# A change to a kernel

A Trainium2 kernel in raw Bass. Each change is traced through the code before it is run; then its result is given, and at the end why.

## The inputs

From the reference program:

~~~python
kernel_name = 'mk_decoder_preln_d1_seqx_r4_fae1e5'
~~~

The reference program's inputs, by name, type and shape:

~~~text
x: float32 [2, 1024, 256]
ctx_768: float32 [2, 154, 192]
L0_attn_Wq: float32 [256, 256]
L0_attn_bq: float32 [256]
L0_attn_Wk: float32 [256, 256]
L0_attn_bk: float32 [256]
L0_attn_Wv: float32 [256, 256]
L0_attn_bv: float32 [256]
L0_attn_Wo: float32 [256, 256]
L0_attn_bo: float32 [256]
L0_xattn_w_q: float32 [256, 1024]
L0_xattn_w_k: float32 [192, 1024]
L0_xattn_w_v: float32 [192, 1024]
L0_xattn_w_o: float32 [1024, 256]
L0_xattn_b_o: float32 [256]
L0_ffn_w_router: float32 [16, 256]
L0_ffn_gate_up_proj: float32 [16, 256, 1024]
L0_ffn_down_proj: float32 [16, 512, 256]
L0_ffn_w_gate: float32 [512, 256]
L0_ffn_w_up: float32 [512, 256]
L0_ffn_w_down: float32 [256, 512]
~~~

## The kernel

This version passes the check below. Parts that the changes do not touch are left out, as marked.

~~~python
from contextlib import ExitStack
import numpy as np
import concourse.bass as bass
from concourse import mybir
F32 = mybir.dt.float32
BF16 = mybir.dt.bfloat16
U32 = mybir.dt.uint32
I32 = mybir.dt.int32
ALU = mybir.AluOpType
ACT = mybir.ActivationFunctionType
AX = mybir.AxisListType
P = 128
B, S, C = 2, 1024, 256
CB = 4
CT = CB * P
NCH = B * S // CT
FC = C // P
NBLK = B * S // P
EPS = 1e-5
NEG = -1.0e30
H, HD = 16, 16
GH = 4
NG = B * H // GH
VW = 32
SELF_SCALE = HD ** -0.5
Q_PART = (0, 0, 0, 1, 1, 2)
K_PART = (0, 1, 2, 0, 1, 0)
NPROD = len(Q_PART)
RUNS = ((0, 3), (3, 2), (5, 1))
KROWS = NPROD * HD
KROWS_M = KROWS + 3
QB = S // P
STEPS = [(qc, kb) for qc in range(S // CT) for kb in [*range(qc * CB, (qc + 1) * CB), *range(qc * CB)]]
NST = len(STEPS)
UNITS = [(h, qb) for h in range(GH) for qb in (0,1,2,3,4,5,6,7)]
NU = len(UNITS)
UNITS_AT = {2: 4, 3: 4, 4: 4, 5: 4, 6: 4, 7: 4, 8: 4, 9: 4}
UNIT_STEPS = list(UNITS_AT)
assert sum(UNITS_AT.values()) == NU
SPLIT_STEP = UNIT_STEPS[-1] + 1
TURN_STEP = (CB + 1, 1)
TURNS = NU + 3
P_SLOTS, S_SLOTS = 8, 3
XH, XD = 16, 64
SK, CD = 154, 192
CK = CD // 2
PAIRS = XH // 2
PK = 2 * SK
KC = 103
NKC = 3
XI = XH * XD
XSCALE = XD ** -0.5
XU = PAIRS * CB
T_LAG, PV_LAG = 3, 5
E, F = 16, 512
FF = F // P
WS = 4
NT = 32
def bcast_rows(v):
    return v.rearrange("(o n) -> o n", o=1).to_broadcast((P, v.shape[0]))
def build(nc, x, ctxT, wq, bq, wk, bk, wv, bv, wo, bo, wqx, wkx, wvx, wox, box, wr, wgu, wdn, wsg, wsu, wsd, out):
    parts_d = nc.dram_tensor("qk_parts", (3, 2, B, C, S), BF16, kind="Internal").ap()
    vx_d = nc.dram_tensor("cross_values", (B, SK, XI), F32, kind="Internal").ap()
    xg_d = nc.dram_tensor("expert_rows_in", (NT * P, C), F32, kind="Internal").ap()
    yg_d = nc.dram_tensor("expert_rows_out", (NT * P, C), F32, kind="Internal").ap()
    with ExitStack() as ctx:
        def sb(name, shape, dt=F32, where=ctx):
            return where.enter_context(nc.sbuf_tensor(name, shape, dt))
        def sem(name):
            return ctx.enter_context(nc.semaphore(name))
        x_all = sb("x_all", [P, NBLK, C])
        ident = sb("ident", [P, P])
        identb = sb("identb", [P, P], BF16)
        maskq = sb("maskq", [P, P], BF16)
        maskk = sb("maskk", [P, P], BF16)
        before = sb("before", [P, P], BF16)
        onesb = sb("onesb", [P, P], BF16)
        xn_all = sb("xn_all", [P, NBLK, C])
        stats = sb("stats", [P, CB, 6])
        mv = sb("mv", [P, CB, 2])
# ... lines 81 to 87 left out
        wr_s = sb("wr_s", [P, FC, E])
        zeros = sb("zeros", [P, C])
        with ExitStack() as attn:
            y_tok = sb("y_tok", [P, NG // 2, QB, 2 * GH * HD], F32, attn)
# ... lines 92 to 128 left out
                xnT_all = sb("xnT_all", [P, FC, B * S], F32, late)
                wsg_s = sb("wsg_s", [P, FC, F], F32, late)
                wsu_s = sb("wsu_s", [P, FC, F], F32, late)
                wsd_s = sb("wsd_s", [P, FF, C], F32, late)
        with ExitStack() as moe:
            sgl = sb("sgl", [P, CT], F32, moe)
            shT = sb("shT", [P, FF, CT], F32, moe)
            lg_all = sb("lg_all", [P, NBLK, E], F32, moe)
            mx = sb("mx", [P, NBLK], F32, moe)
            emx = sb("emx", [P, NBLK], F32, moe)
            score = sb("score", [P, NBLK], F32, moe)
            em99 = sb("em99", [P, E], F32, moe)
            cand = sb("cand", [P, NBLK, E], F32, moe)
            pick = sb("pick", [P, NBLK], F32, moe)
            onehot = sb("onehot", [P, NBLK, E], F32, moe)
            onehotb = sb("onehotb", [P, NBLK, E], BF16, moe)
            steps128 = sb("steps128", [P, NBLK], F32, moe)
            over = sb("over", [P, E, NBLK], F32, moe)
            tiles = sb("tiles", [P, E], F32, moe)
            ones_e = sb("ones_e", [P, E], F32, moe)
            ends = sb("ends", [P, E], F32, moe)
            base_t = sb("base", [P, E], F32, moe)
            posf = sb("posf", [P, NBLK], F32, moe)
            pos = sb("pos", [P, NBLK], U32, moe)
            tno = sb("tno", [1, NT], F32, moe)
            passed = sb("passed", [1, NT, E], F32, moe)
            eotf = sb("eotf", [1, NT], F32, moe)
            eot = sb("eot", [1, NT], I32, moe)
            act_s = [sb(f"act{s}", [P, FF, P], F32, moe) for s in range(2)]
            hT = [sb(f"hT{s}", [P, FF, P], F32, moe) for s in range(2)]
            yo = [sb(f"yo{s}", [P, C], F32, moe) for s in range(2)]
            xgT = [sb(f"xgT{s}", [P, FC, P], F32, moe) for s in range(2)]
            xg = [sb(f"xg{s}", [P, C], F32, moe) for s in range(WS)]
            wgu_s = [sb(f"wgu{s}", [P, FC, 2 * F], F32, moe) for s in range(WS)]
            wdn_s = [sb(f"wdn{s}", [P, FF, C], F32, moe) for s in range(WS)]
        ps = ctx.enter_context(nc.psum_tensor("ps", [P, 8, 512], F32))
        passed_wait = {e: sem(f"passed_{e}") for e in ("dve", "pool", "pe")}
        def wait_apart(eng, name, which, value):
            eng.wait_ge(which, value)
            eng.sem_inc(passed_wait[name], 1)
        class Use:
            def __init__(self, n, slot):
                self.n, self.slot = n, slot
        def use_before(j):
            return Use(j, j % 2)
        def units_of(k):
            first = sum(n for kk, n in UNITS_AT.items() if kk < k)
            return range(first, first + UNITS_AT[k])
        def use_of(g, s, what, u=0, last=False):
            before_out = units_of(TURN_STEP[0])[-1] + 1
            j = {"unit": u + (u >= before_out), "out0": before_out, "max": NU + 1, "out1": NU + 2}[what]
            if last:
                j = {"out0": 0, "out1": 1}[what]
            return Use(g * TURNS + (NU + 1 + j), (NU + 1 + s * TURNS + j) % 2)
        MT_ALL = NU + 1 + (NG - 1) * TURNS + 2 + 2
        class Chain:
            def __init__(self, eng, name):
                self.eng, self.sem, self.base, self.n = eng, sem(name), 0, 0
            def add(self, ins):
                ins.then_inc(self.sem, 1)
                self.n += 1
            def wait(self):
                self.eng.wait_ge(self.sem, self.base + self.n)
            def wait_apart(self, name):
                wait_apart(self.eng, name, self.sem, self.base + self.n)
            def turn(self, i, per):
                self.start, self.per = self.base + self.n, per
                self.base, self.n = i * per + self.start, 0
            def turned(self, turns):
                assert self.n == self.per, (self.n, self.per)
                self.base, self.n = self.start + turns * self.per, 0
# ... lines 200 to 202 left out
        in_cross, in_shared = sem("in_cross"), sem("in_shared")
        zero_rows = sem("zero_rows")
        kx_ready, kx_act, kx_dve = sem("kx_ready"), sem("kx_act"), sem("kx_dve")
        vc_ready, vc_act, vc_dve, vc_out = sem("vc_ready"), sem("vc_act"), sem("vc_dve"), sem("vc_out")
        var_ready, rstd_ready, xn_ready = sem("var_ready"), sem("rstd_ready"), sem("xn_ready")
        t1_ready, xnT_ready = sem("t1_ready"), sem("xnT_ready")
        qk_ready, qk_taken, hi_ready, v_ready, v_taken = sem("qk_ready"), sem("qk_taken"), sem("hi_ready"), sem("v_ready"), sem("v_taken")
        qf_free, mid_ready, lo_ready = sem("qf_free"), sem("mid_ready"), sem("lo_ready")
        hi_out, mid_out, lo_out = sem("hi_out"), sem("mid_out"), sem("lo_out")
        bo_added = sem("bo_added")
        q_in = [sem(f"stack_in{s}") for s in range(2)]
        vp_ready = [sem(f"vp_ready{s}") for s in range(2)]
        shift_in = [sem(f"shift_in{s}") for s in range(2)]
        m_ready, m_taken = sem("m_ready"), sem("m_taken")
        shift_ready = sem("shift_ready")
        s_ready, p_ready, pv_done, o_copied = sem("s_ready"), sem("p_ready"), sem("pv_done"), sem("o_copied")
        ty_ready, yT_ready, wo_done, xn2_ready, box_added = sem("ty_ready"), sem("yT_ready"), sem("wo_done"), sem("xn2_ready"), sem("box_added")
        t2_ready, xnT2_ready = sem("t2_ready"), sem("xnT2_ready")
        vx_free, vx_in = sem("vx_free"), sem("vx_in")
        t3_ready, xnT3_ready = sem("t3_ready"), sem("xnT3_ready")
        var2_ready, rstd2_ready = sem("var2_ready"), sem("rstd2_ready")
        qx_ready, qx_taken = sem("qx_ready"), sem("qx_taken")
        sx_ready, mx_ready, ex_ready, px_ready = sem("sx_ready"), sem("mx_ready"), sem("ex_ready"), sem("px_ready")
        tx_ready, tx_act, tx_dve = sem("tx_ready"), sem("tx_act"), sem("tx_dve")
        ox_ready, ox_act, ox_dve = sem("ox_ready"), sem("ox_act"), sem("ox_dve")
        wox_done, x2_ready, xn3_ready, lg_ready = sem("wox_done"), sem("x2_ready"), sem("xn3_ready"), sem("lg_ready")
        mxl_ready, exp_ready, oh_ready, rank_ready, tno_ready = sem("mxl_ready"), sem("exp_ready"), sem("oh_ready"), sem("rank_ready"), sem("tno_ready")
        xs_ready, pos_ready, eot_ready, scattered = sem("xs_ready"), sem("pos_ready"), sem("eot_ready"), sem("scattered")
        gs_ready, us_ready, gs_silu, hs_ready, us_taken, ds_ready, ds_taken = (sem(n) for n in ("gs_ready", "us_ready", "gs_silu", "hs_ready", "us_taken", "ds_ready", "ds_taken"))
        w_in = [sem(f"w_in{s}") for s in range(WS)]
        xg_in = [sem(f"xg_in{s}") for s in range(WS)]
        te_ready, xgT_ready, ge_ready, ue_ready, silu_ready, he_ready, de_ready, yo_ready = (sem(n) for n in ("te_ready", "xgT_ready", "ge_ready", "ue_ready", "silu_ready", "he_ready", "de_ready", "yo_ready"))
        yo_out = [sem(f"yo_out{s}") for s in range(2)]
        gathered = [sem(f"gathered{n}") for n in range(4)]
        out_ready, stored = sem("out_ready"), sem("stored")
        block = ctx.enter_context(nc.Block())
        @block.sync
        def _(sp):
            def rows(w):
                return w.rearrange("(t p) n -> p t n", p=P)
            def load_context_and_weights():
                sp.dma_start(ctx_s[:], ctxT.rearrange("(t p) n -> p t n", p=CK)).then_inc(in_ctx, 16)
                sp.dma_start(wkx_s[:], wkx.rearrange("(t p) n -> p t n", p=CK)).then_inc(in_ctx, 16)
                sp.dma_start(wvx_s[:], wvx.rearrange("(t p) n -> p t n", p=CK)).then_inc(in_ctx, 16)
                sp.dma_start(x_all[:], x.rearrange("b (k p) c -> p (b k) c", p=P)).then_inc(in_x, 16)
                for n, w in enumerate((wq, wk, wv)):
                    sp.dma_start(wqkv[:, :, n, :], rows(w)).then_inc(in_qkv, 16)
                for n, b_ in enumerate((bq, bk)):
                    sp.dma_start(bqk[:, 2 * n:2 * n + 2], b_.rearrange("(t p) -> p t", p=P), allow_slow_non_contiguous=True).then_inc(in_qkv, 16)
                sp.dma_start(bv_s[:], bcast_rows(bv)).then_inc(in_qkv, 16)
                sp.dma_start(bo_s[:], bcast_rows(bo)).then_inc(in_rest, 16)
                sp.dma_start(box_s[:], bcast_rows(box)).then_inc(in_rest, 16)
                sp.dma_start(wo_s[:], rows(wo)).then_inc(in_rest, 16)
                sp.dma_start(wr_s[:], rows(wr)).then_inc(in_rest, 16)
                sp.wait_ge(ready_zero, 1)
                for t in range(NT):
                    sp.dma_start(xg_d[t * P:(t + 1) * P, :], zeros[:]).then_inc(zero_rows, 16)
            def store_parts(b, cc):
                c = b * 2 + cc
                for j, (ready, done) in enumerate(((hi_ready, hi_out), (mid_ready, mid_out), (lo_ready, lo_out))):
                    for qk in range(2):
                        dst = parts_d[j, qk, bass.ds(b, 1), :, bass.ds(cc * CT, CT)].rearrange("o (m p) t -> p (o m) t", p=P)
                        if qk == 0:
                            sp.wait_ge(ready, c + 1)
                        sp.dma_start(dst, qp[:, j, 2 * qk:2 * qk + 2, :]).then_inc(done, 16)
            def load_stacks(g, s):
                for part, st, qk in ((Q_PART, qst, 0), (K_PART, kst, 1)):
                    for j, n in RUNS:
                        if qk == 0:
                            src = parts_d[part[j]:part[j] + 1, qk].to_broadcast((n, B, C, S))
                        else:
                            src = parts_d[part[j]:part[j] + n, qk]
                        src = src.rearrange("a b (g d h) t -> a (b g) d (h t)", h=GH, d=HD)[:, bass.ds(g, 1)]
                        sp.dma_start(st[s][HD * j:HD * (j + n), :, :].rearrange("p h t -> p (h t)"),
                                     src.rearrange("a o d n -> a (o d) n")).then_inc(q_in[s], 16)
            def load_shift(g, s):
                sp.wait_ge(shift_ready, g + 1)
                for j in range(3):
                    sp.dma_start(qst[s][KROWS + j:KROWS + j + 1, :, :].rearrange("o h (b q) -> o (h b) q", q=P),
                                 nmp[:, j, :]).then_inc(shift_in[s], 16)
            load_context_and_weights()
            sp.wait_ge(vc_act, 4)
            sp.wait_ge(vc_dve, 4)
            sp.dma_start(vx_d.rearrange("b (k p) n -> p b k n", p=SK // 2), vtmp[:]).then_inc(vc_out, 16)
            sp.sem_inc(hi_out, 32)
            sp.sem_inc(mid_out, 32)
# ... lines 289 to 313 left out
            sp.wait_ge(vc_out, 16)
            with sp.Fori(0, B) as b:
                sp.wait_ge(vx_free, b + 1)
                src = vx_d[bass.ds(b, 1)].rearrange("o k (m h d) -> (o k) m h d", m=PAIRS, h=2)
                r = 2 * KC - SK
                for rows_, c, h, k0 in (((0, KC), 0, 0, 0), ((0, SK - KC), 1, 0, KC), ((SK - KC, KC), 1, 1, 0),
                                        ((0, SK - r), 2, 1, r)):
                    n = rows_[1] - rows_[0]
                    sp.dma_start(vx[rows_[0]:rows_[1], :, c, XD * h:XD * h + XD], src[k0:k0 + n, :, h, :]).then_inc(vx_in, 16)
                del r
            sp.wait_ge(eot_ready, 1)
            sp.wait_ge(scattered, 16 * NBLK)
            def load_tile(t, s):
                e = sp.value_load(eot[0:1, bass.ds(t, 1)], min_val=0, max_val=E - 1)
                row = sp.snap(t)
                sp.dma_start(xg[s][:], xg_d.rearrange("(t p) c -> t p c", p=P)[bass.ds(row, 1)].rearrange("o p c -> (o p) c")).then_inc(xg_in[s], 16)
                sp.dma_start(wgu_s[s][:], wgu[bass.ds(e, 1)].rearrange("o (t p) n -> p (o t) n", p=P)).then_inc(w_in[s], 16)
                sp.dma_start(wdn_s[s][:], wdn[bass.ds(e, 1)].rearrange("o (t p) n -> p (o t) n", p=P)).then_inc(w_in[s], 16)
            for s in range(WS):
                load_tile(s, s)
            with sp.Fori(1, NT // WS) as i:
                for s in range(WS):
                    sp.wait_ge(de_ready, i * WS + (s + 1 - WS))
                    load_tile(i * WS + s, s)
            for n in range(4):
                sp.wait_ge(out_ready, n + 1)
                sp.dma_start(out.rearrange("b (k p) c -> p (b k) c", p=P)[:, 4 * n:4 * n + 4, :], x_all[:, 4 * n:4 * n + 4, :]).then_inc(stored, 16)
            sp.wait_ge(stored, 64)
        @block.gpsimd
        def _(pool):
            chain = Chain(pool, "pool_chain")
            def do(ins):
                chain.add(ins)
                chain.wait()
            def tri(t, op, fill, base=0):
                return pool.affine_select(out=t[:], in_=t[:], compare_op=op, fill=fill, base=base,
                                          pattern=[[-1, P]], channel_multiplier=1)
            def powers(ready, done, turn):
                wait_apart(pool, "pool", ready, turn + 1)
                do(pool.tensor_scalar(vpe[:], mv[:, :, 1], EPS, None, ALU.add))
                pool.tensor_tensor(rstd[:], vpe[:], mhalf[:], ALU.pow).then_inc(done, 1)
            do(pool.memset(zeros[:], 0.0))
            pool.sem_inc(ready_zero, 1)
            do(pool.memset(ident[:], 0.0))
            do(tri(ident, ALU.not_equal, 1.0))
            do(pool.memset(identb[:], 0.0))
            do(tri(identb, ALU.not_equal, 1.0))
            pool.sem_inc(ready_const, 1)
            do(pool.memset(kx[:], 0.0))
            pool.sem_inc(ready_zero, 1)
            do(pool.memset(mhalf[:], -0.5))
            with pool.Fori(0, NCH) as c:
                chain.turn(c, 1)
                powers(var_ready, rstd_ready, c)
            chain.turned(NCH)
            do(pool.memset(maskq[:], 0.0))
            do(tri(maskq, ALU.is_ge, NEG))
            do(pool.memset(maskk[:], NEG))
            do(tri(maskk, ALU.is_gt, 0.0))
            do(pool.memset(before[:], 0.0))
            do(tri(before, ALU.is_ge, 1.0))
# ... lines 375 to 384 left out
            for k in range(NBLK):
                ins = pool.tensor_tensor(x_all[:, k, :], x_all[:, k, :], bo_s[:], ALU.add)
                chain.add(ins)
            chain.wait()
            pool.sem_inc(bo_added, 1)
            def copy_values(g, s):
                src = v_all[:].rearrange("p b g k n -> p (b g) k n")[:, bass.ds(g, 1)].rearrange("p o k (h d) -> p (o k) h d", h=GH)
                pool.tensor_copy(vp[s][:, :, :, 0:HD], src).then_inc(vp_ready[s], 1)
            pool.wait_ge(v_taken, NCH + 1)
            copy_values(0, 0)
            copy_values(1, 1)
            with pool.Fori(1, NG // 2) as i:
                for s in range(2):
                    pool.wait_ge(pv_done, i * (2 * NST) + ((s - 1) * NST + 2))
                    copy_values(i * 2 + s, s)
            pool.wait_ge(o_copied, 2 * NG + 1)
            do(pool.memset(px[:], 0.0))
            pool.sem_inc(vx_free, 1)
            for c in range(NCH):
                powers(var2_ready, rstd2_ready, c)
                pool.wait_ge(xn2_ready, c + 1)
                for k in range(c * CB, c * CB + CB):
                    chain.add(pool.tensor_tensor(x_all[:, k, :], x_all[:, k, :], box_s[:], ALU.add))
                chain.wait()
                pool.sem_inc(box_added, 1)
            with pool.Fori(0, NCH) as c:
                chain.turn(c, 1)
                powers(var2_ready, rstd2_ready, c + NCH)
            chain.turned(NCH)
            pool.wait_ge(ox_act, NCH * PAIRS // 2)
            pool.wait_ge(ox_dve, NCH * PAIRS // 2)
            do(pool.iota(em99[:], [[1, E]], base=-99, channel_multiplier=0, allow_small_or_imprecise_dtypes=True))
            do(pool.iota(steps128[:], [[P, NBLK]], base=0, channel_multiplier=0, allow_small_or_imprecise_dtypes=True))
            do(pool.iota(tno[:], [[1, NT]], base=0, channel_multiplier=0, allow_small_or_imprecise_dtypes=True))
            do(pool.memset(ones_e[:], 1.0))
            pool.sem_inc(tno_ready, 1)
            pool.wait_ge(zero_rows, 16 * NT)
            pool.wait_ge(pos_ready, 1)
            for k in range(NBLK):
                pool.wait_ge(xs_ready, k + 1)
                pool.indirect_dma_start(out=xg_d, out_offset=bass.IndirectOffsetOnAxis(ap=pos[:, k:k + 1], axis=0),
                                        in_=xn_all[:, k, :], in_offset=None).then_inc(scattered, 16)
            pool.wait_ge(scattered, 16 * NBLK)
            for s in range(2):
                pool.wait_ge(yo_out[s], 16 * (NT // 2 + 1))
            for k in range(NBLK):
                pool.indirect_dma_start(out=xn_all[:, k, :], out_offset=None, in_=yg_d,
                                        in_offset=bass.IndirectOffsetOnAxis(ap=pos[:, k:k + 1], axis=0)).then_inc(gathered[k // 4], 16)
        @block.scalar
        def _(act):
            act.sem_inc(p_ready, S_SLOTS)
            act.sem_inc(qk_taken, 1)
            act.wait_ge(ready_zero, 2)
            for m in range(PAIRS):
                act.wait_ge(kx_ready, m + 1)
                act.copy(kx[0:XD, :, m, 0:SK], ps[0:XD, m % 4, 0:B * SK].rearrange("p (b k) -> p b k", b=B)).then_inc(kx_act, 1)
            for n in range(0, 8, 2):
                act.wait_ge(vc_ready, n + 1)
                act.copy(vtmp[:, n // 4, n // 2 % 2, 0:512], ps[0:SK // 2, 4 + n % 4, :]).then_inc(vc_act, 1)
            act.wait_ge(in_qkv, 96)
            act.wait_ge(vc_out, 16)
            with act.Fori(0, NCH) as c:
                act.wait_ge(t1_ready, c + 1)
                act.copy(xnT[:], ps[:, 0:2, :]).then_inc(xnT_ready, 1)
                act.wait_ge(qf_free, c + 1)
                act.wait_ge(hi_out, c * 32 + 32)
                for n in range(4):
                    act.wait_ge(qk_ready, c * 4 + (n + 1))
                    act.activation(qf[:, n, :], ps[:, 2 + n, :], ACT.Identity, bias=bqk[:, n:n + 1])
                    ins = act.activation(qp[:, 0, n, :], ps[:, 2 + n, :], ACT.Identity, bias=bqk[:, n:n + 1])
                ins.then_inc(hi_ready, 1)
                act.wait_ge(hi_ready, c + 1)
                act.sem_inc(qk_taken, 1)
            def exps(g, k):
                qc, kb = STEPS[k]
                n = (qc + 1) * CT - max(qc * CT, kb * P)
                act.wait_ge(pv_done, g * NST + (k + 1))
                for h in range(GH):
                    v = k * GH + h
                    act.wait_ge(s_ready, g * (NST * GH) + (v + 1))
                    act.activation(probs[:, v % P_SLOTS, 0:n], ps[:, 4 + v % S_SLOTS, 0:n], ACT.Exp, scale=SELF_SCALE).then_inc(p_ready, 1)
# ... lines 466 to 468 left out
            def copy_output(g, qc):
                act.wait_ge(pv_done, g * NST + ((CB, NST)[qc] + 2))
                act.copy(osb[:, qc, :], ps[:, 7, :]).then_inc(o_copied, 1)
            def steps_from_2(g):
                for k in range(2, NST):
                    exps(g, k)
                    if k == CB:
                        copy_output(g, 0)
# ... lines 477 to 510 left out
                        act.wait_ge(mx_ready, c * XU + (u + 1))
                        for h in range(2):
                            ins = act.activation(px[:, u % 4, SK * h:SK * h + SK], ps[:, (0, 1, 4, 5)[u % 4], SK * h:SK * h + SK], ACT.Exp,
                                                 bias=nmx[:, u % 4, h:h + 1], accum_out=smx[:, u % 4, h:h + 1])
                        ins.then_inc(ex_ready, 1)
                    w = u - PV_LAG - 1
                    if w % CB == CB - 1 and w > 0 and w // CB % 2 == 0 and w // CB < PAIRS:
                        act.wait_ge(ox_ready, c * PAIRS + (w // CB + 1))
                        act.copy(qT[:, w // CB, :], ps[:, 2, :]).then_inc(ox_act, 1)
            def copy_turned(c):
                act.wait_ge(t3_ready, c + 1)
                act.copy(xnT_all[:, :, c * CT:(c + 1) * CT], ps[:, 4 + c % 2 * 2:6 + c % 2 * 2, :]).then_inc(xnT3_ready, 1)
            def silu_shared(c):
                for m in range(FF):
                    act.wait_ge(gs_ready, c * FF + (m + 1))
                    act.wait_ge(hs_ready, c * FF + (m + 1))
                    act.activation(sgl[:], ps[:, 2, :], ACT.Silu).then_inc(gs_silu, 1)
            for c in range(NCH - 1):
                copy_turned(c)
            silu_shared(0)
            copy_turned(NCH - 1)
            silu_shared(1)
            act.wait_ge(mxl_ready, 1)
            act.activation(emx[:], mx[:], ACT.Exp, scale=-1.0).then_inc(exp_ready, 1)
            with act.Fori(2, NCH) as c:
                silu_shared(c)
            for s in range(2):
                act.sem_inc(yo_out[s], 16)
            def put_rows(t, s, i1):
                act.wait_ge(de_ready, t + 1)
                act.wait_ge(yo_out[s], i1 * 16)
                act.copy(yo[s][:], ps[:, 6 + s, 0:C]).then_inc(yo_ready, 1)
                dst = yg_d.rearrange("(t p) c -> t p c", p=P)[bass.ds(t, 1)].rearrange("o p c -> (o p) c")
                act.wait_ge(yo_ready, t + 1)
                act.dma_start(dst, yo[s][:]).then_inc(yo_out[s], 16)
            def silu(t, s):
                act.wait_ge(ge_ready, t + 1)
                act.activation(act_s[s][:], ps[:, 2 + 2 * s, :].rearrange("p (f q) -> p f q", f=FF), ACT.Silu).then_inc(silu_ready, 1)
            silu(0, 0)
            with act.Fori(0, NT // 2 - 1) as i:
                silu(i * 2 + 1, 1)
                put_rows(i * 2, 0, i + 1)
                silu(i * 2 + 2, 0)
                put_rows(i * 2 + 1, 1, i + 1)
            silu(NT - 1, 1)
            put_rows(NT - 2, 0, NT // 2)
            put_rows(NT - 1, 1, NT // 2)
        @block.tensor
        def _(pe):
            def mm(out_, lhsT, rhs, start, stop):
                return pe.matmul(out_, lhsT, rhs, start=start, stop=stop, skip_group_check=True)
            pe.wait_ge(in_ctx, 48)
            for m in range(PAIRS):
                if m >= 4:
                    pe.wait_ge(kx_act, m - 3)
                    pe.wait_ge(kx_dve, m - 3)
                for t in range(2):
# ... lines 568 to 577 left out
            def turn_rows(src, bank, done):
                for k in range(CB):
                    for f in range(FC):
                        ins = pe.transpose(ps[:, bank + f, k * P:(k + 1) * P], src(k, f), ident[:])
                ins.then_inc(done, 1)
# ... lines 583 to 588 left out
            for c in range(NCH):
                pe.wait_ge(xn_ready, c + 1)
                turn_rows(lambda k, f: xn_all[:, c * CB + k, f * P:(f + 1) * P], 0, t1_ready)
                pe.wait_ge(xnT_ready, c + 1)
                pe.wait_ge(qk_taken, c + 1)
# ... lines 594 to 602 left out
            def max_unit(use, s, u):
                h, qb = UNITS[u]
                keys = (qb + 1) * P
                slot = 2 * use.slot
                pe.wait_ge(m_taken, use.n + 1)
                lhsT = qst[s][0:KROWS, h, qb * P:(qb + 1) * P]
                for k0 in range(0, keys, 512):
                    n = min(512, keys - k0)
                    mm(ps[:, slot + k0 // 512, 0:n], lhsT, kst[s][0:KROWS, h, k0:k0 + n], True, False)
                d = qb * P
                mm(ps[:, slot + d // 512, d % 512:d % 512 + P], identb[:], maskq[:], False, True).then_inc(m_ready, 1)
            def turn_max(use):
                pe.wait_ge(m_taken, use.n + 2)
                pe.transpose(ps[:, 2 * use.slot, 0:P], nmax[:], ident[:]).then_inc(m_ready, 1)
            def turn_output(use, g, qc):
                pe.wait_ge(o_copied, g * 2 + (qc + 2))
                pe.wait_ge(m_taken, use.n + 1)
                for k in range(CB):
                    ins = pe.transpose(ps[:, 2 * use.slot, k * P:(k + 1) * P], osb[:, qc, k * P:(k + 1) * P], ident[:])
                ins.then_inc(m_ready, 1)
# ... lines 623 to 636 left out
            def values(g, s, k):
                qc, kb = STEPS[k]
                q0 = max(qc * CT, kb * P)
                n = (qc + 1) * CT - q0
                if k in (0, CB):
                    pe.wait_ge(o_copied, g * 2 + (qc + 1))
                pe.wait_ge(p_ready, g * (NST * GH) + (k * GH + GH + S_SLOTS))
                for h in range(GH):
                    ins = mm(ps[VW * h:VW * h + VW, 7, q0 - qc * CT:CT], vp[s][:, kb, h, :], probs[:, (k * GH + h) % P_SLOTS, 0:n],
                             k in (0, CB), k in (CB - 1, NST - 1))
                ins.then_inc(pv_done, 1)
# ... lines 648 to 654 left out
            def first_steps(g, s, i1):
                pe.wait_ge(vp_ready[s], i1)
                pe.wait_ge(shift_in[s], i1 * 48)
                scores(g, s, 0)
# ... lines 659 to 664 left out
                        def some(h):
                            for u in units[len(units) * h // GH:len(units) * (h + 1) // GH]:
                                max_unit(use_of(g, s, "unit", u), 1 - s, u)
# ... lines 668 to 675 left out
            def turn_group(g, s, next_i1):
                steps_from_2(g, s, next_i1)
                first_steps(g + 1, 1 - s, next_i1)
                values(g, s, NST - 1)
                scores(g + 1, 1 - s, 1)
                turn_output(use_of(g, s, "out1"), g, 1)
                values(g + 1, 1 - s, 0)
# ... lines 683 to 695 left out
            def project(c):
                pe.wait_ge(yT_ready, c + 1)
                for k in range(CB):
                    for f in range(FC):
                        ins = mm(ps[:, 2 + c % 2 * 2 + k // 2, k % 2 * C:(k % 2 + 1) * C], yT[c % 2][:, f, k * P:(k + 1) * P], wo_s[:, f, :], f == 0, f == FC - 1)
                ins.then_inc(wo_done, 1)
            def turn_normed(c):
                pe.wait_ge(xn2_ready, c + 1)
                if c >= 1:
                    pe.wait_ge(xnT2_ready, c)
                turn_rows(lambda k, f: xn_all[:, c * CB + k, f * P:(f + 1) * P], 6, t2_ready)
            for c in range(NCH):
                b, qb = c // 2, c % 2 * CB
# ... lines 709 to 763 left out
            def turn_for_moe(c):
                pe.wait_ge(xn3_ready, c + 1)
                if c >= 2:
                    pe.wait_ge(xnT3_ready, c - 1)
                turn_rows(lambda k, f: xn_all[:, c * CB + k, f * P:(f + 1) * P], 4 + c % 2 * 2, t3_ready)
            def shared_expert(c):
                for m in range(FF):
# ... lines 771 to 778 left out
                pe.wait_ge(us_taken, c * FF + (FF + 1))
                pe.wait_ge(ds_taken, c + 1)
                for k in range(CB):
                    for m in range(FF):
# ... lines 783 to 799 left out
            for k in range(NBLK - 1):
                n = NBLK - 1 - k
                mm(ps[:, 0, (k + 1) * E:NBLK * E], onesb[:], onehotb[:, k:k + 1, :].to_broadcast((P, n, E)), False, k == NBLK - 2)
            for k in range(NBLK):
                ins = mm(ps[:, 1, 0:E], onesb[:], onehotb[:, k, :], k == 0, k == NBLK - 1)
# ... lines 805 to 807 left out
            def turn_tile(t, s, i1):
                pe.wait_ge(xg_in[s], i1 * 16)
                for f in range(FC):
                    ins = pe.transpose(ps[:, s % 2, f * P:(f + 1) * P], xg[s][:, f * P:(f + 1) * P], ident[:])
                ins.then_inc(te_ready, 1)
            def gate_up(t, s, i1):
                pe.wait_ge(w_in[s], i1 * 32)
                pe.wait_ge(xgT_ready, t + 1)
                for half, done in ((0, ge_ready), (1, ue_ready)):
                    for m in range(FF):
                        for f in range(FC):
                            ins = mm(ps[:, 2 + 2 * (s % 2) + half, m * P:(m + 1) * P], wgu_s[s][:, f, half * F + m * P:half * F + (m + 1) * P],
                                     xgT[s % 2][:, f, :], f == 0, f == FC - 1)
                    ins.then_inc(done, 1)
            def down(t, s):
                pe.wait_ge(he_ready, t + 1)
                for m in range(FF):
                    ins = mm(ps[:, 6 + s % 2, 0:C], hT[s % 2][:, m, :], wdn_s[s][:, m, :], m == 0, m == FF - 1)
                ins.then_inc(de_ready, 1)
            pe.wait_ge(ds_taken, NCH + 1)
            turn_tile(0, 0, 1)
            gate_up(0, 0, 1)
            turn_tile(1, 1, 1)
            def tile(t, s, i):
                gate_up(t + 1, (s + 1) % WS, i + 1 + (s + 1) // WS)
                down(t, s)
                turn_tile(t + 2, (s + 2) % WS, i + 1 + (s + 2) // WS)
            with pe.Fori(0, NT // WS - 1) as i:
                for s in range(WS):
                    tile(i * WS + s, s, i)
            i = NT // WS - 1
            for s in range(WS - 2):
                tile(i * WS + s, s, i)
            gate_up(NT - 1, WS - 1, NT // WS)
            down(NT - 2, WS - 2)
            down(NT - 1, WS - 1)
        @block.vector
        def _(dve):
            chain = Chain(dve, "dve_chain")
            def do(ins):
                chain.add(ins)
                chain.wait()
            def norm(block_of, out_of, var, rst, done, turn):
                for k in range(CB):
                    ins = dve.bn_stats(stats[:, k, :], block_of(k))
                    chain.add(ins)
                chain.wait_apart("dve")
                for k in range(CB):
                    ins = dve.bn_aggr(mv[:, k, :], stats[:, k, :])
                ins.then_inc(var, 1)
                dve.wait_ge(rst, turn + 1)
                for k in range(CB):
                    for o in out_of(k):
                        ins = dve.tensor_scalar(o, block_of(k), mv[:, k, 0:1], rstd[:, k:k + 1], ALU.subtract, ALU.mult)
                ins.then_inc(done, 1)
            dve.sem_inc(v_taken, 1)
# ... lines 864 to 876 left out
            with dve.Fori(0, NCH) as c:
                chain.turn(c, CB)
                norm(lambda k: x_all[:, bass.ds(c * CB + k, 1), :].rearrange("p o c -> p (o c)"),
                     lambda k: [xn_all[:, bass.ds(c * CB + k, 1), :].rearrange("p o c -> p (o c)")],
                     var_ready, rstd_ready, xn_ready, c)
            chain.turned(NCH)
            dve.wait_ge(in_qkv, 96)
            with dve.Fori(0, B) as b:
                with dve.Fori(0, S // CT) as cc:
                    c = b * 2 + cc
                    dve.wait_ge(hi_ready, c + 1)
                    chain.turn(c, 1)
                    do(dve.tensor_tensor(qr[:], qf[:], qp[:, 0], ALU.subtract))
                    dve.sem_inc(qf_free, 1)
# ... lines 891 to 896 left out
                    for k in range(CB):
                        ins = dve.tensor_tensor(v_all[:, bass.ds(b, 1), :, bass.ds(cc * CB + k, 1), :].rearrange("p o g q n -> p (o g) (q n)"),
                                                ps[:, 6 + k // 2, k % 2 * C:(k % 2 + 1) * C].rearrange("p (g n) -> p g n", g=GH),
                                                bv_s[:].rearrange("p (g n) -> p g n", g=GH), ALU.add)
                    ins.then_inc(v_taken, 1)
                    dve.wait_ge(lo_ready, c + 1)
            chain.turned(NCH)
            def take_max(use, u):
                h, qb = UNITS[u]
                keys = (qb + 1) * P
                slot = 2 * use.slot
                dve.wait_ge(m_ready, use.n + 1)
                dve.tensor_reduce(nmax[:, h * QB + qb:h * QB + qb + 1], ps[:, slot:slot + 2, :].rearrange("p a n -> p (a n)")[:, 0:keys], AX.X, ALU.max,
                                  negate=True).then_inc(m_taken, 1)
            def split_max(use):
                dve.wait_ge(m_ready, use.n + 1)
                t = ps[0:NU, 2 * use.slot, 0:P]
                do(dve.tensor_copy(nmp[:, 0, :], t))
                dve.tensor_tensor(nmr[:], t, nmp[:, 0, :], ALU.subtract).then_inc(m_taken, 1)
                dve.wait_ge(m_taken, use.n + 3)
                do(dve.tensor_copy(nmp[:, 1, :], nmr[:]))
                dve.tensor_tensor(nmp[:, 2, :], nmr[:], nmp[:, 1, :], ALU.subtract).then_inc(shift_ready, 1)
            def take_output(use, i, s, qc):
                dve.wait_ge(m_ready, use.n + 1)
                o = ps[:, 2 * use.slot, :].rearrange("p (k h w) -> p k h w", k=CB, h=GH)
                do(dve.reciprocal(rsum[:, qc], o[:, :, :, HD:HD + 1]))
                dst = y_tok[:, bass.ds(i, 1), qc * CB:(qc + 1) * CB, s * GH * HD:(s + 1) * GH * HD].rearrange("p o k (h d) -> p (o k) h d", h=GH)
                dve.tensor_tensor(dst, o[:, :, :, 0:HD], rsum[:, qc].to_broadcast((P, CB, GH, HD)), ALU.mult).then_inc(m_taken, 1)
            def steps_from_2(i, s, lookahead):
                g = i * 2 + s
                for k in range(2, NST):
                    if lookahead and k in UNIT_STEPS:
                        for u in units_of(k):
                            take_max(use_of(g, s, "unit", u), u)
                    if lookahead and k == SPLIT_STEP:
                        split_max(use_of(g, s, "max"))
                    if k == TURN_STEP[0]:
                        take_output(use_of(g, s, "out0", last=not lookahead), i, s, 0)
# ... lines 935 to 937 left out
            with dve.Fori(0, NG // 2 - 1) as i:
                chain.turn(i, 8)
                for s in range(2):
                    steps_from_2(i, s, True)
                    take_output(use_of(i * 2 + s, s, "out1"), i, s, 1)
            chain.turned(NG // 2 - 1)
            i = NG // 2 - 1
            steps_from_2(i, 0, True)
# ... lines 946 to 949 left out
            for c in range(NCH):
                dve.wait_ge(wo_done, c + 1)
                xc = x_all[:, c * CB:(c + 1) * CB, :]
                do(dve.tensor_tensor(xc, xc, ps[:, 2 + c % 2 * 2:4 + c % 2 * 2, :].rearrange("p a (k c) -> p (a k) c", k=2), ALU.add))
                norm(lambda k: x_all[:, c * CB + k, :], lambda k: [xn_all[:, c * CB + k, :]], var2_ready, rstd2_ready, xn2_ready, c)
            dve.wait_ge(vx_free, 1)
            with dve.Fori(0, NCH) as c:
                chain.turn(c, CB + 1 + XU)
                def rows(k):
                    return x_all[:, bass.ds(c * CB + k, 1), :].rearrange("p o c -> p (o c)")
                xc = x_all[:, bass.ds(c * CB, CB), :]
                for u in range(XU + PV_LAG + 2):
                    w = u - T_LAG - 1
# ... lines 963 to 968 left out
                    if u < XU:
                        dve.wait_ge(sx_ready, c * XU + (u + 1))
                        dve.tensor_reduce(nmx[:, u % 4, :], ps[:, (0, 1, 4, 5)[u % 4], 0:PK].rearrange("p (h k) -> p h k", h=2), AX.X, ALU.max,
                                          negate=True).then_inc(mx_ready, 1)
                    w = u - 1
                    if 0 <= w < XU:
                        dve.wait_ge(ex_ready, c * XU + (w + 1))
                        do(dve.reciprocal(rsx[:, w % 4, :], smx[:, w % 4, :]))
                        for h in range(2):
                            pp = px[:, w % 4, SK * h:SK * h + SK]
                            ins = dve.tensor_scalar(pp, pp, rsx[:, w % 4, h:h + 1], None, ALU.mult)
                        ins.then_inc(px_ready, 1)
                    w = u - PV_LAG - 1
# ... lines 982 to 985 left out
                dve.wait_ge(box_added, c + 1)
                chain.add(dve.tensor_tensor(xc, xc, ps[:, 0:2, :].rearrange("p a (k c) -> p (a k) c", k=2), ALU.add))
                chain.wait_apart("dve")
                dve.sem_inc(x2_ready, 1)
                norm(rows, lambda k: [xn_all[:, bass.ds(c * CB + k, 1), :].rearrange("p o c -> p (o c)")],
                     var2_ready, rstd2_ready, xn3_ready, c + NCH)
            chain.turned(NCH)
            dve.sem_inc(hs_ready, 1)
            dve.sem_inc(us_taken, 1)
            dve.sem_inc(ds_taken, 1)
            dve.sem_inc(gs_silu, 1)
            def gate_shared(c):
                for m in range(FF):
                    dve.wait_ge(gs_silu, c * FF + (m + 2))
                    dve.wait_ge(us_ready, c * FF + (m + 1))
                    dve.tensor_tensor(shT[:, m, :], sgl[:], ps[:, 3, :], ALU.mult).then_inc(us_taken, 1)
                    dve.wait_ge(us_taken, c * FF + (m + 2))
                    dve.sem_inc(hs_ready, 1)
                dve.wait_ge(ds_ready, c + 1)
                xc = x_all[:, bass.ds(c * CB, CB), :]
                do(dve.tensor_tensor(xc, xc, ps[:, 4:6, :].rearrange("p a (k c) -> p (a k) c", k=2), ALU.add))
                dve.sem_inc(ds_taken, 1)
            gate_shared(0)
            dve.wait_ge(tno_ready, 1)
# ... lines 1010 to 1012 left out
            def per_block(t):
                return t[:].rearrange("p (k o) -> p k o", o=1).to_broadcast(shape)
            def per_expert(t):
                return t[:].rearrange("p (o e) -> p o e", o=1).to_broadcast(shape)
            dve.tensor_reduce(mx[:], lg_all[:], AX.X, ALU.max).then_inc(mxl_ready, 1)
            dve.wait_ge(mxl_ready, 1)
            do(dve.tensor_tensor(cand[:], lg_all[:], per_block(mx), ALU.is_ge))
            do(dve.tensor_tensor(cand[:], cand[:], per_expert(em99), ALU.mult))
            do(dve.tensor_reduce(pick[:], cand[:], AX.X, ALU.min))
            do(dve.tensor_tensor(onehot[:], per_expert(em99), per_block(pick), ALU.is_equal))
            dve.tensor_copy(onehotb[:], onehot[:]).then_inc(oh_ready, 1)
            gate_shared(1)
            dve.wait_ge(rank_ready, 1)
            do(dve.tensor_tensor(over[:], ps[:, 1, 0:E].rearrange("p (e o) -> p e o", o=1).to_broadcast((P, E, NBLK)),
                                 steps128[:].rearrange("p (o k) -> p o k", o=1).to_broadcast((P, E, NBLK)), ALU.is_gt))
            do(dve.tensor_reduce(tiles[:], over[:], AX.X, ALU.add))
            do(dve.tensor_tensor_scan(ends[:], ones_e[:], tiles[:], 0.0, ALU.mult, ALU.add))
            do(dve.tensor_tensor(passed[:], ends[0:1, :].rearrange("p (o e) -> p o e", o=1).to_broadcast((1, NT, E)),
                                 tno[:].rearrange("p (t o) -> p t o", o=1).to_broadcast((1, NT, E)), ALU.is_le))
            do(dve.tensor_reduce(eotf[:], passed[:], AX.X, ALU.add))
            do(dve.tensor_scalar(eotf[:], eotf[:], float(E - 1), None, ALU.min))
            dve.tensor_copy(eot[:], eotf[:]).then_inc(eot_ready, 1)
            do(dve.tensor_tensor(base_t[:], ends[:], tiles[:], ALU.subtract))
            do(dve.tensor_scalar(base_t[:], base_t[:], float(P), None, ALU.mult))
            do(dve.tensor_tensor(cand[:], ps[:, 0, 0:NBLK * E].rearrange("p (k e) -> p k e", e=E), per_expert(base_t), ALU.add))
            do(dve.tensor_tensor(cand[:], cand[:], onehot[:], ALU.mult))
            do(dve.tensor_reduce(posf[:], cand[:], AX.X, ALU.add))
            dve.tensor_copy(pos[:], posf[:]).then_inc(pos_ready, 1)
            dve.wait_ge(exp_ready, 1)
            do(dve.tensor_scalar(score[:], emx[:], 1.0, None, ALU.add))
            do(dve.reciprocal(score[:], score[:]))
            for k in range(NBLK):
                dve.tensor_scalar(xn_all[:, k, :], xn_all[:, k, :], score[:, k:k + 1], None, ALU.mult).then_inc(xs_ready, 1)
            with dve.Fori(0, NCH - 2) as i:
                chain.turn(i, 1)
                gate_shared(i + 2)
            chain.turned(NCH - 2)
            def take_rows(t, s):
                dve.wait_ge(te_ready, t + 1)
                dve.tensor_copy(xgT[s][:], ps[:, s, 0:C].rearrange("p (f q) -> p f q", f=FC)).then_inc(xgT_ready, 1)
            def gated(t, s):
                dve.wait_ge(silu_ready, t + 1)
                dve.wait_ge(ue_ready, t + 1)
                dve.tensor_tensor(hT[s][:], act_s[s][:], ps[:, 3 + 2 * s, :].rearrange("p (f q) -> p f q", f=FF), ALU.mult).then_inc(he_ready, 1)
            take_rows(0, 0)
            gated(0, 0)
            take_rows(1, 1)
            with dve.Fori(0, NT // 2 - 1) as i:
                gated(i * 2 + 1, 1)
                take_rows(i * 2 + 2, 0)
                gated(i * 2 + 2, 0)
                take_rows(i * 2 + 3, 1)
            gated(NT - 1, 1)
            for n in range(4):
                dve.wait_ge(gathered[n], 64)
                xc = x_all[:, 4 * n:4 * n + 4, :]
                dve.tensor_tensor(xc, xc, xn_all[:, 4 * n:4 * n + 4, :], ALU.add).then_inc(out_ready, 1)
_OUT = ("out_dram", (B, S, C))
def kernel(**inputs):
    import concourse.bacc as bacc
    from concourse.bass_utils import run_bass_kernel_spmd
    def a(name):
        return np.asarray(inputs[name])
    def by_group(w):
        return w.reshape(-1, H // GH, GH, HD).swapaxes(-1, -2).reshape(w.shape)
    arrays = {
        "x": a("x"), "ctxT": a("ctx_768").transpose(2, 0, 1).reshape(CD, B * SK),
        "wq": by_group(a("L0_attn_Wq")), "bq": by_group(a("L0_attn_bq")),
        "wk": by_group(a("L0_attn_Wk")), "bk": by_group(a("L0_attn_bk")),
        "wv": a("L0_attn_Wv"), "bv": a("L0_attn_bv"), "wo": a("L0_attn_Wo"), "bo": a("L0_attn_bo"),
        "wqx": a("L0_xattn_w_q"), "wkx": a("L0_xattn_w_k"), "wvx": a("L0_xattn_w_v"), "wox": a("L0_xattn_w_o"), "box": a("L0_xattn_b_o"),
        "wr": a("L0_ffn_w_router").T, "wgu": a("L0_ffn_gate_up_proj"), "wdn": a("L0_ffn_down_proj"),
        "wsg": a("L0_ffn_w_gate").T, "wsu": a("L0_ffn_w_up").T, "wsd": a("L0_ffn_w_down").T,
    }
    arrays = {k: np.ascontiguousarray(v) for k, v in arrays.items()}
    nc = bacc.Bacc("TRN2", target_bir_lowering=False, num_devices=1)
    aps = {k: nc.dram_tensor(k + "_dram", v.shape, mybir.dt.from_np(v.dtype), kind="ExternalInput").ap() for k, v in arrays.items()}
    out = nc.dram_tensor(_OUT[0], _OUT[1], F32, kind="ExternalOutput").ap()
    build(nc, **aps, out=out)
    r = run_bass_kernel_spmd(nc, [{k + "_dram": v for k, v in arrays.items()}], core_ids=[0])
    return np.asarray(r.results[0][_OUT[0]])
~~~

## The check

Each version is built for the chip and then run in the instruction-level simulator with its race detector on. The run must end, and the outputs must be finite and agree with the reference within bounds. A version can fail by a data race, a semaphore race, a deadlock, NaN or inf, wrong values, a read of memory that it has not written, or a refusal by the build. The simulator fills memory that was never written with NaN and refuses most reads of bytes that still belong to an earlier tile. The race detector takes semaphore waits and drains, with what follows from them, as order. Queue order serves between TensorE's matmuls and transposes, except in the row-tile case below; on another engine it does not order a compute instruction's write after an earlier compute instruction's read, whatever the distance. It also counts as data races, when nothing orders them, two engines on one PSUM bank and 32-partition quadrant, reads included; two matmuls from different row tiles of one tiling mode into one bank and quadrant; and two Pool instructions in which different Q7 cores both read or both write the same 16 partitions, the cores being counted from each operand's start partition. A wait on an engine's compute instruction covers its earlier compute instructions. Most reads of SBUF or PSUM bytes last written under another tensor's name are refused, padding included.

## Change 1, to the kernel above

~~~diff
--- before.py
+++ after.py
@@ -154,6 +154,9 @@
             passed = sb("passed", [1, NT, E], F32, moe)
             eotf = sb("eotf", [1, NT], F32, moe)
             eot = sb("eot", [1, NT], I32, moe)
+            used = sb("used", [1, NT], F32, moe)
+            usedn = sb("usedn", [1, 2], F32, moe)
+            filled = sb("filled", [1, 2], I32, moe)
             act_s = [sb(f"act{s}", [P, FF, P], F32, moe) for s in range(2)]
             hT = [sb(f"hT{s}", [P, FF, P], F32, moe) for s in range(2)]
             yo = [sb(f"yo{s}", [P, C], F32, moe) for s in range(2)]
@@ -234,6 +237,7 @@
         te_ready, xgT_ready, ge_ready, ue_ready, silu_ready, he_ready, de_ready, yo_ready = (sem(n) for n in ("te_ready", "xgT_ready", "ge_ready", "ue_ready", "silu_ready", "he_ready", "de_ready", "yo_ready"))
         yo_out = [sem(f"yo_out{s}") for s in range(2)]
         gathered = [sem(f"gathered{n}") for n in range(4)]
+        filled_ready = sem("filled_ready")
         out_ready, stored = sem("out_ready"), sem("stored")
         block = ctx.enter_context(nc.Block())
         @block.sync
@@ -257,6 +261,8 @@
                 sp.wait_ge(ready_zero, 1)
                 for t in range(NT):
                     sp.dma_start(xg_d[t * P:(t + 1) * P, :], zeros[:]).then_inc(zero_rows, 16)
+                for t in range(E, NT):
+                    sp.dma_start(yg_d[t * P:(t + 1) * P, :], zeros[:]).then_inc(zero_rows, 16)
             def store_parts(b, cc):
                 c = b * 2 + cc
                 for j, (ready, done) in enumerate(((hi_ready, hi_out), (mid_ready, mid_out), (lo_ready, lo_out))):
@@ -418,15 +424,17 @@
             do(pool.iota(tno[:], [[1, NT]], base=0, channel_multiplier=0, allow_small_or_imprecise_dtypes=True))
             do(pool.memset(ones_e[:], 1.0))
             pool.sem_inc(tno_ready, 1)
-            pool.wait_ge(zero_rows, 16 * NT)
+            pool.wait_ge(zero_rows, 16 * (2 * NT - E))
             pool.wait_ge(pos_ready, 1)
             for k in range(NBLK):
                 pool.wait_ge(xs_ready, k + 1)
                 pool.indirect_dma_start(out=xg_d, out_offset=bass.IndirectOffsetOnAxis(ap=pos[:, k:k + 1], axis=0),
                                         in_=xn_all[:, k, :], in_offset=None).then_inc(scattered, 16)
+            pool.wait_ge(filled_ready, 1)
             pool.wait_ge(scattered, 16 * NBLK)
+            counts = [pool.value_load(filled[0:1, s:s + 1], min_val=16 * (E // 2 + 1), max_val=16 * (NT // 2 + 1)) for s in range(2)]
             for s in range(2):
-                pool.wait_ge(yo_out[s], 16 * (NT // 2 + 1))
+                wait_apart(pool, "pool", yo_out[s], counts[s])
             for k in range(NBLK):
                 pool.indirect_dma_start(out=xn_all[:, k, :], out_offset=None, in_=yg_d,
                                         in_offset=bass.IndirectOffsetOnAxis(ap=pos[:, k:k + 1], axis=0)).then_inc(gathered[k // 4], 16)
@@ -536,6 +544,7 @@
                 silu_shared(c)
             for s in range(2):
                 act.sem_inc(yo_out[s], 16)
+            act.wait_ge(zero_rows, 16 * (2 * NT - E))
             def put_rows(t, s, i1):
                 act.wait_ge(de_ready, t + 1)
                 act.wait_ge(yo_out[s], i1 * 16)
@@ -1038,6 +1047,10 @@
             do(dve.tensor_tensor(cand[:], cand[:], onehot[:], ALU.mult))
             do(dve.tensor_reduce(posf[:], cand[:], AX.X, ALU.add))
             dve.tensor_copy(pos[:], posf[:]).then_inc(pos_ready, 1)
+            do(dve.tensor_tensor(used[:], ends[0:1, E - 1:E].to_broadcast((1, NT)), tno[:], ALU.is_gt))
+            do(dve.tensor_reduce(usedn[:], used[:].rearrange("o (i s) -> o s i", s=2), AX.X, ALU.add))
+            do(dve.tensor_scalar(usedn[:], usedn[:], 16.0, 16.0, ALU.mult, ALU.add))
+            dve.tensor_copy(filled[:], usedn[:]).then_inc(filled_ready, 1)
             dve.wait_ge(exp_ready, 1)
             do(dve.tensor_scalar(score[:], emx[:], 1.0, None, ALU.add))
             do(dve.reciprocal(score[:], score[:]))
~~~

### Trace

1. The hunks in order.
- SBUF: `used` [1,32] F32, `usedn` [1,2] F32 and `filled` [1,2] I32 in `moe`.
- Semaphore `filled_ready`.
- SP: 16 more zero DMAs into `yg_d` tiles 16..31, on `zero_rows`.
- Pool: the `zero_rows` target goes from 512 to 16*(64-16) = 768. New are a wait on `filled_ready` and two value loads, and the waits on `yo_out[s]` take loaded values instead of 272.
- ACT: a wait for `zero_rows` 768 before the expert loop.
- DVE: four instructions after `pos`, the last one incrementing `filled_ready`.

2. `zero_rows`. SP issues 32 DMAs into `xg_d` and 16 into `yg_d`, so 48*16 = 768. Many are in flight on one semaphore, but both waiters ask for the full total, which no partial set can reach. The source `zeros` is covered by `sp.wait_ge(ready_zero, 1)`. SP waits for nothing new, so ACT's wait cannot close a cycle.

3. Do zero writes into `yg_d` tiles 16..31 collide with ACT's stores there? `act.wait_ge(zero_rows, 768)` stands before the first `put_rows` on the issuing sequencer, and the full count means the data has landed. The Pool gather is also behind 768.

4. DVE arithmetic. `ends` is complete through `do(...)`. Its entry 15 is the total T of expert tiles. With 2048 tokens and tiles of 128 rows, T is at least 16 and at most 16+15 = 31. `used[t]` = (T > t). Operands: `ends[0:1, 15:16]` broadcast to (1,32) and `tno` [1,32], both on partition 0 in SBUF, so they share a start quadrant. `tno` comes from Pool and is covered by `tno_ready`.

5. `used` viewed as "o (i s) -> o s i" is [1,2,16], reduced on X to [1,2], so parity s gets the number of t = 2i+s below T. T=16 gives 8 and 8, T=23 gives 12 and 11, T=31 gives 16 and 15. Times 16 plus 16: 144/144, 208/192, 272/256. The bounds in `value_load` are 16*(8+1) = 144 and 16*17 = 272, so every value fits. All are exact in fp32 and in the I32 copy.

6. Same-engine dependencies: each of the first three new instructions goes through `do`, which waits on `dve_chain`. `tensor_copy(filled)` reads `usedn` after that wait, and nothing later writes `usedn` or `filled`. The chain grows by three. `chain.turn(i, 1)` later takes `self.start = self.base + self.n`, so the rest follows, and `turned` asserts only the per-turn count, still 1 in `gate_shared`.

7. Who writes `filled` before Pool reads it? Only DVE's copy, whose completion raises `filled_ready`. Pool waits for 1 and then loads both words. DVE reaches this copy before it scales `xn_all`, without needing Pool's scatter, so there is no cycle.

8. `yo_out[s]` values. ACT adds 16 to each first. Trip i=0: `put_rows(0, 0, 1)` waits `yo_out[0] >= 16`, then its DMA takes it to 32. i=1: tile 2 waits 32 and takes it to 48. Middle, tile 16 (i=8): waits 144, reaches 160. Last: tile 30 waits 256, reaches 272. Only one DMA per semaphore is in flight, so value 16*(n+1) means precisely that the first n tiles of that parity landed.
With T=16, Pool passes at 144 after tiles 0,2,...,14 and 1,3,...,15. Could tile 16's partial increments meet that wait? No: its DMA is issued only behind ACT's own wait for 144.

9. Does the gather need a row beyond those tiles? `pos` is the expert base plus rank. The bases come from `ends - tiles` times 128, so all `pos` are below 128*T. Every needed row lies in a tile with t < T, and both parities are awaited.

10. The gather now overlaps ACT's stores of tiles T..31. By rows these are disjoint. If the whole `yg_d` operand counted as read, the stores would race with it. The printed passing code scatters 16 indirect DMAs into `xg_d` with only `xs_ready` between them. The Trainium skill says two DMAs on one queue are not ordered, so whole-tensor accounting would put those writes in conflict too. That points to accounting by rows, though reads are not shown directly. If a read check spans the whole source, tiles 0..15 were written by experts (T >= 16) and 16..31 by zeros, so it finds no NaN.

11. The gather writes `xn_all` earlier than before. Its readers: the scatter DMAs, closed by `scattered >= 256`; DVE scaling, ordered by `xs_ready`; PE transposes, which precede the logits, `mx`, and hence `pos`. The shared expert's PE lines are partly left out; the printed transposed copy `xnT_all` is its evident input. Expert tiles use `xg`, `wgu_s`, `wdn_s`, none of them `xn_all`. The final DVE add waits for `gathered[n] >= 64`, four DMAs per semaphore in full.

12. Removed cover: nobody now waits for 272 on `yo_out`. The stores beyond Pool's loaded counts write only `yg_d` padding tiles, which no later instruction reads. SP ends on `stored`. An outstanding store at the end alters no output, and every such DMA can complete.

13. The wait with a loaded value: loop-derived runtime values already serve `wait_ge` in many places, and `wait_apart` adds an increment of `passed_pool`, on which the printed code never waits. `filled[0:1, s:s+1]` starts at a multiple of 4 bytes and is I32, like `eot`.

14. Space: growth is 144 bytes plus padding. The limit total cannot be formed because allocations are left out. Printed `moe` tensors sum to about 82 KiB, and whether a shifted tail meets the `late` tensors depends on lines left out.

15. Forecast: the arithmetic, the counts and the orders hold. The riskiest new access is the gather from `yg_d` beside ACT's stores of unused tiles, closed for real rows by `wait_apart(pool, "pool", yo_out[s], counts[s])` with `pos` below 128*T. What remains is a race report if the indirect read counts as the whole tensor, and the shift in layout. The version is expected to pass.

Verdict before the run: it passes the check (chance of passing: 73 in 100).

### Result

The version failed with a semaphore race.

~~~text
SemaphoreRace: The program ends on core 0 but no engine of the core is ordered after these semaphore increments. Wait for each on core 0 before the program ends (a plain Pool drain also waits for Pool's own DMAs):
  semaphore $210 yo_out0: Activation (I-1718) (incremented it to 272)
  semaphore $211 yo_out1: Activation (I-1723) (incremented it to 272)
~~~

## Trying a fix

The message says that the program can end before the increments that bring `yo_out0` and `yo_out1` to 272. ACT first adds 16 to each semaphore. Each parity then gets NT // 2 = 16 stores of 16, so the total is 272. Its last stores come from `put_rows(NT - 2, 0, NT // 2)` and `put_rows(NT - 1, 1, NT // 2)`. These wait only for 256 before they issue. Pool used to wait for 272. The change's `wait_apart(pool, "pool", yo_out[s], counts[s])` waits for the count of filled tiles, which is below 272 for at least one parity. Step 12 saw this cover go and judged it harmless. A repair has to supply a full wait that does not hold the gather. The end of ACT's stream suits this, since Pool's wait stays as the change made it.

~~~diff
--- before.py
+++ after.py
@@ -565,4 +565,6 @@
             put_rows(NT - 2, 0, NT // 2)
             put_rows(NT - 1, 1, NT // 2)
+            for s in range(2):
+                act.wait_ge(yo_out[s], 16 * (NT // 2 + 1))
         @block.tensor
         def _(pe):
~~~

ACT now ends only after both semaphores reach 16 * 17 = 272, the exact total of its own increments, so both reported increments are covered. The stores are already issued and need nothing further, so no cycle can form. No memory is added, and the Pool gather still starts on the loaded counts. `zero_rows`, `filled_ready` and `gathered` already have full waits. The remaining risk is wrong values or a race that the first report hid, which seems small. Chance of passing: 90 in 100.

The patched version passed the check.

The patched version passed in the simulator and was not run on a chip. The run confirms that ACT's two closing waits for 272 cure the fault: they order both final increments before the program ends and add no order beyond that. Pool still waits for `counts[s]`, so the gather keeps its possible overlap with the late stores. ACT's end is held, not the gather. The run does not show how large that overlap is.

## Why change 1 failed

The deciding rule comes from the message: each semaphore increment by a DMA must be ordered before the end of the program on some engine. Before the change, Pool's wait for `16 * (NT // 2 + 1)` gave that order, and `gathered`, `out_ready` and `stored` carried it to SP's end. The late stores write only unused tiles of `yg_d`, so this run's output was not at stake. What a chip does with them outstanding at program end was not run.

The trace in hindsight. Step 12 went wrong. It found the place, "nobody now waits for 272 on `yo_out`", then closed it with "An outstanding store at the end alters no output, and every such DMA can complete". It weighed only the data and assumed that an increment needs no waiter by the end. Its "nobody" is also too broad: at T=31 Pool's loaded target for parity 0 is still 272. The check counts a semaphore race as a failure of its own, apart from a data race. Step 5's own table (T=31 gives 272 and 256) beside step 8's last trip (272) already shows that Pool's new wait cannot cover the final increment of parity 1, whatever the routing.

Step 15 said that "the counts and the orders hold", which repeats the error. It left as residual risks the whole-tensor reading of the gather and the layout. Neither was reported, and the patched version passes with the same gather beside ACT's stores and the same new tensors. The arithmetic of steps 2, 5 and 8 stands on recount.

To carry over. When a change removes, lowers or makes data-dependent the only wait for a DMA semaphore's final value, compare its smallest possible target with the last increment, and find which engine is still ordered after that increment before the program ends, even if the data is unused.
